# Reworked tail of the MLP pipeline: output layer spread over four PSUM quadrants, last-block layers reordered, final stores and relu split across engines

A Trainium2 kernel in raw Bass, reviewed for correctness before it was run.

## The reference

~~~python
import numpy as np
import jax
import jax.numpy as jnp
def _softmax(x, axis=-1):
    return jax.nn.softmax(x, axis=axis)
def _gelu(x):
    return jax.nn.gelu(x, approximate=True)
def _silu(x):
    return jax.nn.silu(x)
def _sigmoid(x):
    return jax.nn.sigmoid(x)
def _layernorm(x, axis=-1, eps=1e-05):
    m = jnp.mean(x, axis=axis, keepdims=True)
    v = jnp.var(x, axis=axis, keepdims=True)
    return (x - m) / jnp.sqrt(v + eps)
def _scatter_add(tgt, idx, src, axis=0):
    return tgt.at[idx].add(src)
def _segment_sum(src, seg, n):
    return jax.ops.segment_sum(src, seg, n)
kernel_name = 'mk_dlrm_tower_d1_rec_r8_2e50d0'
def setup_inputs(seed: int=0):
    np.random.seed(seed)
    _w = jnp.asarray
    def _rec_inputs():
        import jax
        import jax.numpy as jnp
        _tk = jax.random.key(seed)
        dense_ctx = jax.random.normal(jax.random.fold_in(_tk, 190), (2048, 16), jnp.float32)
        ids = jnp.stack([jax.random.randint(jax.random.fold_in(_tk, 200 + f), (2048,), 0, v, jnp.int32) for f, v in enumerate([1250, 12500, 1000, 1000, 1250, 1250, 1000, 1000, 1000, 125000, 12500, 12500, 1000, 12500, 1250, 12500, 1000, 1250, 1250, 1000, 12500, 1250, 1000, 12500, 1000, 12500, 1000])], axis=1)
        tbl_0 = 0.05 * jax.random.normal(jax.random.fold_in(_tk, 500 + 0), (1250, 128), jnp.float32)
        tbl_1 = 0.05 * jax.random.normal(jax.random.fold_in(_tk, 500 + 1), (12500, 128), jnp.float32)
        tbl_2 = 0.05 * jax.random.normal(jax.random.fold_in(_tk, 500 + 2), (1000, 128), jnp.float32)
        tbl_3 = 0.05 * jax.random.normal(jax.random.fold_in(_tk, 500 + 3), (1000, 128), jnp.float32)
        tbl_4 = 0.05 * jax.random.normal(jax.random.fold_in(_tk, 500 + 4), (1250, 128), jnp.float32)
        tbl_5 = 0.05 * jax.random.normal(jax.random.fold_in(_tk, 500 + 5), (1250, 128), jnp.float32)
        tbl_6 = 0.05 * jax.random.normal(jax.random.fold_in(_tk, 500 + 6), (1000, 128), jnp.float32)
        tbl_7 = 0.05 * jax.random.normal(jax.random.fold_in(_tk, 500 + 7), (1000, 128), jnp.float32)
        tbl_8 = 0.05 * jax.random.normal(jax.random.fold_in(_tk, 500 + 8), (1000, 128), jnp.float32)
        tbl_9 = 0.05 * jax.random.normal(jax.random.fold_in(_tk, 500 + 9), (125000, 128), jnp.float32)
        tbl_10 = 0.05 * jax.random.normal(jax.random.fold_in(_tk, 500 + 10), (12500, 128), jnp.float32)
        tbl_11 = 0.05 * jax.random.normal(jax.random.fold_in(_tk, 500 + 11), (12500, 128), jnp.float32)
        tbl_12 = 0.05 * jax.random.normal(jax.random.fold_in(_tk, 500 + 12), (1000, 128), jnp.float32)
        tbl_13 = 0.05 * jax.random.normal(jax.random.fold_in(_tk, 500 + 13), (12500, 128), jnp.float32)
        tbl_14 = 0.05 * jax.random.normal(jax.random.fold_in(_tk, 500 + 14), (1250, 128), jnp.float32)
        tbl_15 = 0.05 * jax.random.normal(jax.random.fold_in(_tk, 500 + 15), (12500, 128), jnp.float32)
        tbl_16 = 0.05 * jax.random.normal(jax.random.fold_in(_tk, 500 + 16), (1000, 128), jnp.float32)
        tbl_17 = 0.05 * jax.random.normal(jax.random.fold_in(_tk, 500 + 17), (1250, 128), jnp.float32)
        tbl_18 = 0.05 * jax.random.normal(jax.random.fold_in(_tk, 500 + 18), (1250, 128), jnp.float32)
        tbl_19 = 0.05 * jax.random.normal(jax.random.fold_in(_tk, 500 + 19), (1000, 128), jnp.float32)
        tbl_20 = 0.05 * jax.random.normal(jax.random.fold_in(_tk, 500 + 20), (12500, 128), jnp.float32)
        tbl_21 = 0.05 * jax.random.normal(jax.random.fold_in(_tk, 500 + 21), (1250, 128), jnp.float32)
        tbl_22 = 0.05 * jax.random.normal(jax.random.fold_in(_tk, 500 + 22), (1000, 128), jnp.float32)
        tbl_23 = 0.05 * jax.random.normal(jax.random.fold_in(_tk, 500 + 23), (12500, 128), jnp.float32)
        tbl_24 = 0.05 * jax.random.normal(jax.random.fold_in(_tk, 500 + 24), (1000, 128), jnp.float32)
        tbl_25 = 0.05 * jax.random.normal(jax.random.fold_in(_tk, 500 + 25), (12500, 128), jnp.float32)
        tbl_26 = 0.05 * jax.random.normal(jax.random.fold_in(_tk, 500 + 26), (1000, 128), jnp.float32)
        _rk = jax.random.fold_in(_tk, 7)
        W_top1 = 0.0521996 * jax.random.normal(jax.random.fold_in(_tk, 801), (367, 512), jnp.float32)
        W_top2 = 0.0441942 * jax.random.normal(jax.random.fold_in(_tk, 802), (512, 256), jnp.float32)
        W_top3 = 0.0625 * jax.random.normal(jax.random.fold_in(_tk, 803), (256, 1), jnp.float32)
        b_top1 = jnp.zeros((512,), jnp.float32)
        b_top2 = jnp.zeros((256,), jnp.float32)
        return (dense_ctx, ids, tbl_0, tbl_1, tbl_2, tbl_3, tbl_4, tbl_5, tbl_6, tbl_7, tbl_8, tbl_9, tbl_10, tbl_11, tbl_12, tbl_13, tbl_14, tbl_15, tbl_16, tbl_17, tbl_18, tbl_19, tbl_20, tbl_21, tbl_22, tbl_23, tbl_24, tbl_25, tbl_26, W_top1, b_top1, W_top2, b_top2, W_top3)
    dense_ctx, ids, tbl_0, tbl_1, tbl_2, tbl_3, tbl_4, tbl_5, tbl_6, tbl_7, tbl_8, tbl_9, tbl_10, tbl_11, tbl_12, tbl_13, tbl_14, tbl_15, tbl_16, tbl_17, tbl_18, tbl_19, tbl_20, tbl_21, tbl_22, tbl_23, tbl_24, tbl_25, tbl_26, W_top1, b_top1, W_top2, b_top2, W_top3 = _rec_inputs()
    def _L0_rec_setup():
        import jax, jax.numpy as jnp
        import numpy as np
        def _tri_indices(num_feas):
            return np.array([i * num_feas + j for j in range(1, num_feas) for i in range(j)], dtype=np.int32)
        key = jax.random.key(seed)
        batch, num_feas, embed_dim = (2048, 27, 128)
        inputs = jax.random.normal(key, (batch, num_feas, embed_dim), dtype=jnp.float32)
        return {'inputs': inputs, 'num_feas': num_feas}
    _L0_rec_all = _L0_rec_setup()
    _L0_rec_in = {k: v for k, v in _L0_rec_all.items() if k in ()}
    del _L0_rec_all
    return {'dense_ctx': dense_ctx, 'ids': ids, 'tbl_0': tbl_0, 'tbl_1': tbl_1, 'tbl_2': tbl_2, 'tbl_3': tbl_3, 'tbl_4': tbl_4, 'tbl_5': tbl_5, 'tbl_6': tbl_6, 'tbl_7': tbl_7, 'tbl_8': tbl_8, 'tbl_9': tbl_9, 'tbl_10': tbl_10, 'tbl_11': tbl_11, 'tbl_12': tbl_12, 'tbl_13': tbl_13, 'tbl_14': tbl_14, 'tbl_15': tbl_15, 'tbl_16': tbl_16, 'tbl_17': tbl_17, 'tbl_18': tbl_18, 'tbl_19': tbl_19, 'tbl_20': tbl_20, 'tbl_21': tbl_21, 'tbl_22': tbl_22, 'tbl_23': tbl_23, 'tbl_24': tbl_24, 'tbl_25': tbl_25, 'tbl_26': tbl_26, 'W_top1': W_top1, 'b_top1': b_top1, 'W_top2': W_top2, 'b_top2': b_top2, 'W_top3': W_top3}
def reference(dense_ctx, ids, tbl_0, tbl_1, tbl_2, tbl_3, tbl_4, tbl_5, tbl_6, tbl_7, tbl_8, tbl_9, tbl_10, tbl_11, tbl_12, tbl_13, tbl_14, tbl_15, tbl_16, tbl_17, tbl_18, tbl_19, tbl_20, tbl_21, tbl_22, tbl_23, tbl_24, tbl_25, tbl_26, W_top1, b_top1, W_top2, b_top2, W_top3):
    import jax
    import jax.numpy as jnp
    def _L0_rec_ref(inputs, num_feas):
        import jax, jax.numpy as jnp
        import numpy as np
        def _tri_indices(num_feas):
            return np.array([i * num_feas + j for j in range(1, num_feas) for i in range(j)], dtype=np.int32)
        dot = jnp.einsum('bnd,bmd->bnm', inputs, inputs)
        idx = jnp.asarray(_tri_indices(num_feas))
        flat = dot.reshape(inputs.shape[0], num_feas * num_feas)
        return flat[:, idx]
    e = jnp.stack([tbl_0[ids[:, 0]], tbl_1[ids[:, 1]], tbl_2[ids[:, 2]], tbl_3[ids[:, 3]], tbl_4[ids[:, 4]], tbl_5[ids[:, 5]], tbl_6[ids[:, 6]], tbl_7[ids[:, 7]], tbl_8[ids[:, 8]], tbl_9[ids[:, 9]], tbl_10[ids[:, 10]], tbl_11[ids[:, 11]], tbl_12[ids[:, 12]], tbl_13[ids[:, 13]], tbl_14[ids[:, 14]], tbl_15[ids[:, 15]], tbl_16[ids[:, 16]], tbl_17[ids[:, 17]], tbl_18[ids[:, 18]], tbl_19[ids[:, 19]], tbl_20[ids[:, 20]], tbl_21[ids[:, 21]], tbl_22[ids[:, 22]], tbl_23[ids[:, 23]], tbl_24[ids[:, 24]], tbl_25[ids[:, 25]], tbl_26[ids[:, 26]]], axis=1)
    z = _L0_rec_ref(e, 27)
    z = z.reshape(z.shape[0], -1)
    h = jnp.concatenate([z, dense_ctx], axis=1)
    h = jnp.maximum(h @ W_top1 + b_top1, 0.0)
    h = jnp.maximum(h @ W_top2 + b_top2, 0.0)
    y = h @ W_top3
    return y
_drawn_inputs = setup_inputs
def setup_inputs(seed=0):
    import zlib
    import numpy as np
    out = dict(_drawn_inputs(seed))
    spreads = {'b_top1': (0.0, 0.1), 'b_top2': (0.0, 0.1)}
    factors = {}
    for name, (base, spread) in spreads.items():
        noise = np.random.default_rng([zlib.crc32(name.encode()), seed]).standard_normal(out[name].shape)
        drawn = base * np.exp(spread * noise) if base else spread * noise
        out[name] = jnp.asarray(drawn.astype(out[name].dtype))
    for name, factor in factors.items():
        out[name] = (out[name] * factor).astype(out[name].dtype)
    return out
~~~

## The kernel before

This version passed the check below.

~~~python
import concourse.bass as bass
from concourse import mybir
from contextlib import ExitStack
P = 128
BATCH, D = 2048, 128
FEATURES = 27
DENSE = 16
ONEHOT = [2, 3, 6, 7, 8, 12, 16, 19, 22, 24, 26]
GATHERED = [f for f in range(FEATURES) if f not in ONEHOT]
NG, NO = len(GATHERED), len(ONEHOT)
NO_FIRST = 7
LATE = ONEHOT[NO_FIRST:]
DMA_RING = 4096
BLK = 256
BLOCKS = BATCH // BLK
TILES = BLK // P
NT = BATCH // P
QUAD = 4
NQ = BLK // QUAD
PAD = P // QUAD
VOCAB = 1000
CHUNKS = 8
VP = VOCAB // CHUNKS
PART = 2
PARTS = CHUNKS // PART
MASK_RING = 5
IDB_RING = 3
GROUP = 4
NGR = NG // GROUP
NGR_FIRST = NGR + len(LATE) // GROUP
SLOTS = GATHERED + ONEHOT
SLOT = FEATURES
RING = 5
def looked_up(b):
    return NO if b > 0 else NO_FIRST
def pairs(b):
    return (looked_up(b) + 1) // 2
def lookup(b, f):
    return f if b == 0 else NO_FIRST + NO * (b - 1) + f
def pair(b, v):
    return v if b == 0 else pairs(0) + pairs(1) * (b - 1) + v
def groups(t):
    return NGR if t >= TILES else NGR_FIRST
def group(t, g):
    return NGR_FIRST * min(t, TILES) + NGR * max(t - TILES, 0) + g
def group_slot(g):
    return GROUP * g if g < NGR else NG + NO_FIRST
UNIT_Q = 8
UNITS = NQ // UNIT_Q
UNITS_TILE = UNITS // TILES
H1, H2 = 512, 256
M1, M2 = H1 // P, H2 // P
MLP_STEPS = M1 + M2 + 1
MLP_FREED = M2 + 1
STRIDE = FEATURES + 1
KMAX = 13
I_CHUNKS = [(0, 9), (9, 18), (18, 26)]
DENSE_HALF = DENSE // 2
DENSE_AT = 9 * KMAX
FAR_AT = 8 * KMAX
BIAS_AT = FAR_AT + 13
K_ROWS = [DENSE_AT + DENSE_HALF, DENSE_AT + DENSE_HALF, BIAS_AT + 1]
PARTS_UNTIL = [6, 12, 18, 24, 29, 34, 39, NO * PARTS]
SPLIT_Z_AT, LAYER1_AT, SPLIT_H1_AT, LAYER2_AT, LAYER3_AT = 3, (3, 4, 5, 6), (5, 7), 7, 0
GROUPS_AT = {0: [0], 1: [1], 2: [2], 3: [3, 4]}
FIRST_GROUPS_AT = {1: 0, 2: 1, 3: 2, 5: 3, 6: 4}
def unit_parts(u):
    return [(k // PARTS, k % PARTS) for k in range(PARTS_UNTIL[u - 1] if u > 0 else 0, PARTS_UNTIL[u])]
def build(nc, ids_gather, ids_onehot, dense, tables, w1, b1, w2, b2, w3, y):
    f32, f32r, i32 = mybir.dt.float32, mybir.dt.float32r, mybir.dt.int32
    ALU = mybir.AluOpType
    ACT = mybir.ActivationFunctionType
    dots_dram = nc.dram_tensor("dots_dram", (BLOCKS, P, FEATURES * NQ), f32).ap()
    with ExitStack() as ctx:
        def sb(name, shape, dt):
            return ctx.enter_context(nc.sbuf_tensor(name, shape, dt))
        def pb(name, shape):
            return ctx.enter_context(nc.psum_tensor(name, shape, f32))
        def sem(name):
            return ctx.enter_context(nc.semaphore(name))
        tab_hi = sb("tab_hi", [P, NO, CHUNKS, D], f32r)
        tab_lo = sb("tab_lo", [P, NO, CHUNKS, D], f32r)
        emb = sb("emb", [P, 2, BLK * SLOT], f32)
        rows = sb("rows", [P, RING, GROUP, D], f32)
        idx = sb("idx", [P, group(NT, 0) * GROUP], i32)
        idb = sb("idb", [P, IDB_RING, BLK], i32)
        mask = sb("mask", [P, MASK_RING, PART, BLK], f32r)
        dots = sb("dots", [P, 2, FEATURES * NQ], f32)
        zT = sb("zT", [P, 3, BLK], f32)
        z_hi = sb("z_hi", [P, 3, BLK], f32r)
        z_lo = sb("z_lo", [P, 3, BLK], f32r)
        w1_hi = sb("w1_hi", [P, 3, H1], f32r)
        w1_lo = sb("w1_lo", [P, 3, H1], f32r)
        w2_hi = sb("w2_hi", [P, M1, H2], f32r)
        w2_lo = sb("w2_lo", [P, M1, H2], f32r)
        w3_sb = sb("w3_sb", [P, M2], f32)
        b2_sb = sb("b2_sb", [P, M2], f32)
        h1_hi = sb("h1_hi", [P, M1, BLK], f32r)
        h1_lo = sb("h1_lo", [P, M1, BLK], f32r)
        h2 = sb("h2", [P, M2, BLK], f32)
        ident = sb("ident", [P, P], f32)
        cmp_i = sb("cmp_i", [P, CHUNKS], i32)
        cmp = sb("cmp", [P, CHUNKS], f32)
        STAGES = 6
        staged = [emb[0:VP, 1, k * CHUNKS * D:(k + 1) * CHUNKS * D] for k in range(STAGES)]
        w1_staged = dots[:, 1, 0:3 * H1].rearrange("p (c n) -> p c n", c=3)
        w2_staged = [zT[:, c, :] for c in range(3)] + [h2[:, 0, :]]
        samples = [emb[:, k, :].rearrange("p (b s) -> p b s", s=SLOT) for k in range(2)]
        y_sb = h2[0:1, 0, :]
        tile_ps = pb("tile_ps", [P, 2, 512])
        onehot_ps = pb("onehot_ps", [P, 2, 512])
        dots_ps = pb("dots_ps", [P, 2, 512])
        mlp_ps = pb("mlp_ps", [P, 2, 512])
        idx_in = sem("idx_in")
        table_in = [sem(f"table_in{f}") for f in range(NO)]
        idb_in = [sem(f"idb_in{k}") for k in range(IDB_RING)]
        w1_in = sem("w1_in")
        weights_in = sem("weights_in")
        gathered = [sem(f"gathered{k}") for k in range(RING)]
        ident_zeroed = sem("ident_zeroed")
        ident_ready = sem("ident_ready")
        cmp_iota = sem("cmp_iota")
        cmp_ready = sem("cmp_ready")
        hi_ready = sem("hi_ready")
        lo_ready = sem("lo_ready")
        dots_ps_zero = sem("dots_ps_zero")
        mask_ready = sem("mask_ready")
        mask_used = sem("mask_used")
        tile_ps_full = sem("tile_ps_full")
        tile_ps_empty = sem("tile_ps_empty")
        onehot_ps_empty = sem("onehot_ps_empty")
        dots_ps_full = sem("dots_ps_full")
        dots_ps_empty = sem("dots_ps_empty")
        mlp_ps_full = sem("mlp_ps_full")
        mlp_ps_empty = sem("mlp_ps_empty")
        dots_out = [sem(f"dots_out{k}") for k in range(2)]
        last_out = [sem(f"last_out{q}") for q in range(TILES)]
        z_in = [sem(f"z_in{c}") for c in range(3)]
        last_z_in = [sem(f"last_z_in{c}") for c in range(3)]
        dense_in = sem("dense_in")
        z_hi_ready = sem("z_hi_ready")
        z_split = sem("z_split")
        w1_hi_ready = sem("w1_hi_ready")
        w1_lo_ready = sem("w1_lo_ready")
        w2_hi_ready = sem("w2_hi_ready")
        w2_lo_ready = sem("w2_lo_ready")
        ones_ready = sem("ones_ready")
        h1_hi_ready = sem("h1_hi_ready")
        h1_split = sem("h1_split")
        y_out = sem("y_out")
        block = ctx.enter_context(nc.Block())
        LAST = BLOCKS - 1
        @block.sync
        def _(sp):
            def load_idb(b, f):
                n = lookup(b, f)
                if n >= IDB_RING:
                    sp.wait_ge(mask_ready, PARTS * (n - IDB_RING + 1))
                sp.dma_start(idb[:, n % IDB_RING, :],
                             ids_onehot[f:f + 1, b * BLK:(b + 1) * BLK].broadcast_to([P, BLK])
                             ).then_inc(idb_in[n % IDB_RING], 16)
            def load_table(f):
                if f >= STAGES:
                    sp.wait_ge(lo_ready, f - STAGES + 1)
                for a, z in ((0, 112), (112, VP)):
                    sp.dma_start(staged[f % STAGES][a:z, :],
                                 tables[ONEHOT[f]].rearrange("(p c) d -> p (c d)", c=CHUNKS)[a:z, :]
                                 ).then_inc(table_in[f], 16)
            def load_weights():
                row = 0
                for c, rows_in in enumerate(K_ROWS[:2] + [BIAS_AT]):
                    sp.dma_start(w1_staged[0:rows_in, c, :], w1[row:row + rows_in, :]).then_inc(w1_in, 16)
                    row += rows_in
                sp.dma_start(w1_staged[BIAS_AT:BIAS_AT + 1, 2, :], b1).then_inc(w1_in, 16)
                for c in range(M1):
                    sp.dma_start(w2_staged[c], w2[c * P:(c + 1) * P, :]).then_inc(weights_in, 16)
                sp.dma_start(w3_sb[:, :], w3).then_inc(weights_in, 16)
                sp.dma_start(b2_sb[:, :], b2).then_inc(weights_in, 16)
            def load_dense(b):
                if b == 0:
                    sp.wait_ge(ones_ready, 1)
                else:
                    sp.wait_ge(z_split, 3 * b)
                sp.dma_start(zT[DENSE_AT:DENSE_AT + DENSE_HALF, 0:2, :],
                             dense[:, b * BLK:(b + 1) * BLK].rearrange("(c p) x -> p c x", c=2)
                             ).then_inc(dense_in, 16)
            def store_dots(b, at, src, ng, landed):
                for s in range(QUAD):
                    dst = bass.AP(dots_dram.tensor, b * P * FEATURES * NQ + at + s * ng,
                                  [[FEATURES * QUAD * ng, PAD], [QUAD * ng, FEATURES], [1, ng]])
                    sp.dma_start(dst, src[PAD * s:PAD * (s + 1), :].rearrange("p (j g) -> p j g", g=ng)
                                 ).then_inc(landed, 16)
            def load_z(b, at, cols, ng, arrived):
                row, first = QUAD * ng, b * P * FEATURES * NQ + at
                for c, (a, z) in enumerate(I_CHUNKS):
                    src = bass.AP(dots_dram.tensor, first + (STRIDE * a + 1) * row,
                                  [[row, KMAX], [STRIDE * row, z - a], [1, row]])
                    sp.dma_start(zT[0:(z - a) * KMAX, c, cols], src).then_inc(arrived[c], 16)
                src = bass.AP(dots_dram.tensor, first + (KMAX + 1) * row, [[STRIDE * row, 13], [1, row]])
                sp.dma_start(zT[FAR_AT:FAR_AT + 13, 2, cols], src).then_inc(arrived[2], 16)
            def store_y(b):
                sp.wait_ge(mlp_ps_empty, MLP_FREED * (b + 1))
                sp.dma_start(y[0:1, b * BLK:(b + 1) * BLK], y_sb).then_inc(y_out, 16)
            sp.dma_start(idx[:, :], ids_gather).then_inc(idx_in, 16)
            for f in range(IDB_RING):
                load_idb(0, f)
                load_table(f)
            for f in range(IDB_RING, NO_FIRST):
                load_table(f)
                load_idb(0, f)
            for f in range(NO_FIRST, NO):
                load_table(f)
                if f - NO_FIRST < IDB_RING:
                    load_idb(1, f - NO_FIRST)
            load_weights()
            for b in range(BLOCKS):
                if b > 0:
                    sp.wait_ge(dots_ps_empty, UNITS * b)
                    store_dots(b - 1, 0, dots[:, (b - 1) % 2, :], NQ, dots_out[(b - 1) % 2])
                if b < LAST:
                    load_idb(b + 1, IDB_RING)
                if b > 0:
                    load_dense(b - 1)
                    sp.wait_ge(dots_out[(b - 1) % 2], 16 * QUAD * ((b - 1) // 2 + 1))
                    load_z(b - 1, 0, slice(0, BLK), NQ, z_in)
                if b < LAST:
                    load_idb(b + 1, IDB_RING + 1)
                if b >= 2:
                    store_y(b - 2)
                if b < LAST:
                    for f in range(IDB_RING + 2, NO):
                        load_idb(b + 1, f)
                if b + 2 < BLOCKS:
                    for f in range(IDB_RING):
                        load_idb(b + 2, f)
            half = FEATURES * NQ // TILES
            for q in range(TILES):
                sp.wait_ge(dots_ps_empty, UNITS * LAST + UNITS_TILE * (q + 1))
                store_dots(LAST, q * P * half, dots[:, LAST % 2, q * half:(q + 1) * half], NQ // TILES,
                           last_out[q])
            load_dense(LAST)
            for q in range(TILES):
                sp.wait_ge(last_out[q], 16 * QUAD)
                load_z(LAST, q * P * half, slice(q * P, (q + 1) * P), NQ // TILES,
                       z_in if q == 0 else last_z_in)
            store_y(LAST - 1)
            sp.wait_ge(y_out, 16 * LAST)
            store_y(LAST)
            sp.wait_ge(y_out, 16 * BLOCKS)
        @block.gpsimd
        def _(pool):
            nc.gpsimd.iota(cmp_i[:, :], pattern=[[1, CHUNKS]], base=0, channel_multiplier=CHUNKS
                           ).then_inc(cmp_iota, 1)
            nc.gpsimd.memset(ident[:, :], 0.0).then_inc(ident_zeroed, 1)
            pool.wait_ge(ident_zeroed, 1)
            nc.gpsimd.affine_select(out=ident[:, :], in_=ident[:, :], compare_op=ALU.not_equal, fill=1.0,
                                    base=0, pattern=[[-1, P]], channel_multiplier=1).then_inc(ident_ready, 1)
            pool.wait_ge(ident_ready, 1)
            pool.wait_ge(idx_in, 16)
            for t in range(NT):
                for g in range(groups(t)):
                    n = group(t, g)
                    if n >= RING:
                        pool.wait_ge(tile_ps_full, n - RING + 1)
                    for i in range(GROUP):
                        feature, at = SLOTS[group_slot(g) + i], GROUP * n + i
                        nc.gpsimd.indirect_dma_start(
                            rows[:, n % RING, i, :], None, tables[feature][:, :],
                            bass.IndirectOffsetOnAxis(idx[:, at:at + 1], 0)
                            ).then_inc(gathered[n % RING], 16)
        @block.scalar
        def _(act):
            def split_hi(f):
                act.wait_ge(table_in[f], 32)
                nc.scalar.copy(tab_hi[0:VP, f, :, :].rearrange("p c d -> p (c d)"), staged[f % STAGES]
                               ).then_inc(hi_ready, 1)
            def empty_onehot(b, v):
                a, z = 2 * v, min(2 * v + 2, looked_up(b))
                act.wait_ge(mask_used, PARTS * lookup(b, z))
                nc.scalar.copy(samples[b % 2][:, :, NG + a:NG + z],
                               onehot_ps[:, pair(b, v) % 2, 0:(z - a) * BLK].rearrange(
                                   "p (k b) -> p b k", k=z - a)
                               ).then_inc(onehot_ps_empty, 1)
            def empty_group(t, g):
                b, q, at = t // TILES, t % TILES, group_slot(g)
                n = group(t, g)
                act.wait_ge(tile_ps_full, n + 1)
                nc.scalar.copy(samples[b % 2][:, q * P:(q + 1) * P, at:at + GROUP],
                               tile_ps[:, n % 2, :].rearrange("p (k b) -> p b k", k=GROUP)
                               ).then_inc(tile_ps_empty, 1)
            def empty_dots(b, u):
                act.wait_ge(dots_ps_full, UNITS * b + u + 1)
                if u == 0 and b == 1:
                    act.wait_ge(w1_lo_ready, 1)
                if u == 0 and b >= 2:
                    act.wait_ge(dots_out[b % 2], 16 * QUAD * (b // 2))
                if b < LAST:
                    dst = dots[:, b % 2, :].rearrange("p (j g) -> p j g", g=NQ)
                    at = u * UNIT_Q
                else:
                    q = u // UNITS_TILE
                    dst = dots[:, b % 2, :].rearrange("p (q j g) -> p q j g", q=TILES, j=FEATURES)[:, q]
                    at = u % UNITS_TILE * UNIT_Q
                nc.scalar.copy(dst[:, :, at:at + UNIT_Q],
                               dots_ps[:, u % 2, 0:UNIT_Q * FEATURES].rearrange("p (c j) -> p j c", c=UNIT_Q)
                               ).then_inc(dots_ps_empty, 1)
            def relu1(b, k):
                act.wait_ge(mlp_ps_full, MLP_STEPS * b + 2 * k + 2)
                nc.scalar.activation(h1_hi[:, 2 * k:2 * k + 2, :].rearrange("p m b -> p (m b)"),
                                     mlp_ps[:, k, :], ACT.Relu).then_inc(h1_hi_ready, 1)
            def relu2(b):
                if b > 0:
                    act.wait_ge(y_out, 16 * b)
                for m in range(M2):
                    act.wait_ge(mlp_ps_full, MLP_STEPS * b + M1 + m + 1)
                    nc.scalar.activation(h2[:, m, :], mlp_ps[:, m, 0:BLK], ACT.Relu, bias=b2_sb[:, m:m + 1]
                                         ).then_inc(mlp_ps_empty, 1)
            def empty_y(b):
                act.wait_ge(mlp_ps_full, MLP_STEPS * (b + 1))
                if b < LAST:
                    dst = y_sb.rearrange("p (g s) -> p g s", s=QUAD)
                    src = mlp_ps[0:1, 0, 0:BLK].rearrange("p (s g) -> p g s", s=QUAD)
                else:
                    dst = y_sb.rearrange("p (q g s) -> p q g s", q=TILES, s=QUAD)
                    src = mlp_ps[0:1, 0, 0:BLK].rearrange("p (q s g) -> p q g s", q=TILES, s=QUAD)
                nc.scalar.copy(dst, src).then_inc(mlp_ps_empty, 1)
            def split_w1_hi():
                act.wait_ge(w1_in, 16 * 4)
                for c in range(3):
                    moved = nc.scalar.copy(w1_hi[0:K_ROWS[c], c, :], w1_staged[0:K_ROWS[c], c, :])
                moved.then_inc(w1_hi_ready, 1)
            def split_w2_hi():
                act.wait_ge(weights_in, 16 * (M1 + 2))
                for c in range(M1):
                    moved = nc.scalar.copy(w2_hi[:, c, :], w2_staged[c])
                moved.then_inc(w2_hi_ready, 1)
            split_hi(0)
            split_hi(1)
            for f in range(NO_FIRST):
                split_hi(f + 2)
                if f % 2 == 1 or f == NO_FIRST - 1:
                    empty_onehot(0, f // 2)
                if f in FIRST_GROUPS_AT:
                    empty_group(0, FIRST_GROUPS_AT[f])
            for f in range(NO_FIRST + 2, NO):
                split_hi(f)
            for b in range(BLOCKS):
                for u in range(UNITS):
                    t = TILES * b + u // UNITS_TILE + 1
                    for g in GROUPS_AT[u % UNITS_TILE]:
                        if t < NT and g < groups(t):
                            if t == TILES and g == 0:
                                act.wait_ge(lo_ready, NO)
                            empty_group(t, g)
                    empty_dots(b, u)
                    if b < LAST:
                        for f, h in unit_parts(u):
                            if h == PARTS - 1 and (f % 2 == 1 or f == NO - 1):
                                if b == 0 and f == 1:
                                    act.wait_ge(lo_ready, NO)
                                empty_onehot(b + 1, f // 2)
                    if b == 0 and u == 4:
                        split_w1_hi()
                    if b == 0 and u == 5:
                        split_w2_hi()
                    if b > 1 and u == LAYER3_AT:
                        empty_y(b - 2)
                    if 0 < b < LAST:
                        for k in range(M1 // 2):
                            if u == LAYER1_AT[2 * k + 1]:
                                relu1(b - 1, k)
                        if u == LAYER2_AT:
                            relu2(b - 1)
            for b in (LAST - 1, LAST):
                for k in range(M1 // 2):
                    relu1(b, k)
                relu2(b)
                empty_y(b)
        @block.vector
        def _(dve):
            def masks(b, f, h):
                k = lookup(b, f)
                if h == 0:
                    dve.wait_ge(idb_in[k % IDB_RING], 16 * (k // IDB_RING + 1))
                n = PARTS * k + h
                if n >= MASK_RING:
                    dve.wait_ge(mask_used, n - MASK_RING + 1)
                for c in range(PART):
                    at = h * PART + c
                    made = nc.vector.tensor_scalar(mask[0:VP, n % MASK_RING, c, :],
                                                   idb[0:VP, k % IDB_RING, :],
                                                   cmp[0:VP, at:at + 1], None, ALU.is_equal)
                made.then_inc(mask_ready, 1)
            def split_lo(f):
                dve.wait_ge(hi_ready, f + 1)
                nc.vector.tensor_tensor(
                    tab_lo[0:VP, f, :, :].rearrange("p c d -> p (c d)"), staged[f % STAGES],
                    tab_hi[0:VP, f, :, :].rearrange("p c d -> p (c d)").bitcast(f32),
                    ALU.subtract).then_inc(lo_ready, 1)
            def split_w1_lo():
                dve.wait_ge(w1_hi_ready, 1)
                for c in range(3):
                    made = nc.vector.tensor_tensor(w1_lo[0:K_ROWS[c], c, :], w1_staged[0:K_ROWS[c], c, :],
                                                   w1_hi[0:K_ROWS[c], c, :].bitcast(f32), ALU.subtract)
                made.then_inc(w1_lo_ready, 1)
            def split_w2_lo():
                dve.wait_ge(w2_hi_ready, 1)
                for c in range(M1):
                    made = nc.vector.tensor_tensor(w2_lo[:, c, :], w2_staged[c],
                                                   w2_hi[:, c, :].bitcast(f32), ALU.subtract)
                made.then_inc(w2_lo_ready, 1)
                dve.wait_ge(w2_lo_ready, 1)
                nc.vector.memset(zT[BIAS_AT // 32 * 32:P, 2, :], 1.0).then_inc(ones_ready, 1)
            def split_z(b, c):
                if c == 0:
                    dve.wait_ge(dense_in, 16 * (b + 1))
                dve.wait_ge(z_in[c], (32 if c == 2 else 16) * (b + 1))
                if b == LAST:
                    dve.wait_ge(last_z_in[c], 32 if c == 2 else 16)
                nc.vector.tensor_copy(z_hi[0:K_ROWS[c], c, :], zT[0:K_ROWS[c], c, :]
                                      ).then_inc(z_hi_ready, 1)
                dve.wait_ge(z_hi_ready, 3 * b + c + 1)
                nc.vector.tensor_tensor(z_lo[0:K_ROWS[c], c, :], zT[0:K_ROWS[c], c, :],
                                        z_hi[0:K_ROWS[c], c, :].bitcast(f32), ALU.subtract
                                        ).then_inc(z_split, 1)
            def split_h1(b, k):
                dve.wait_ge(h1_hi_ready, M1 // 2 * b + k + 1)
                lo, hi = [x[:, 2 * k:2 * k + 2, :].rearrange("p m b -> p (m b)") for x in (h1_lo, h1_hi)]
                nc.vector.scalar_tensor_tensor(lo, mlp_ps[:, k, :], 0.0, hi.bitcast(f32), ALU.max,
                                               ALU.subtract).then_inc(h1_split, 1)
            dve.wait_ge(cmp_iota, 1)
            nc.vector.tensor_copy(cmp[:, :], cmp_i[:, :]).then_inc(cmp_ready, 1)
            nc.vector.memset(dots_ps[:, :, :], 0.0).then_inc(dots_ps_zero, 1)
            dve.wait_ge(cmp_ready, 1)
            for f in range(NO_FIRST):
                for h in range(PARTS):
                    if f == 0 and h == PARTS - 1:
                        split_lo(0)
                    if h == PARTS - 1:
                        split_lo(f + 1)
                    masks(0, f, h)
            for b in range(BLOCKS):
                for u in range(UNITS):
                    if b < LAST:
                        for i, (f, h) in enumerate(unit_parts(u)):
                            masks(b + 1, f, h)
                            if b == 0 and h == PARTS - 1 and NO_FIRST + 1 + f < NO:
                                split_lo(NO_FIRST + 1 + f)
                            if b > 0 and u == SPLIT_Z_AT and i % 2 == 1:
                                split_z(b - 1, i // 2)
                            if b > 0 and i == 1 and u in SPLIT_H1_AT:
                                split_h1(b - 1, SPLIT_H1_AT.index(u))
                    if b == 0 and u == 4:
                        split_w1_lo()
                    if b == 0 and u == 5:
                        split_w2_lo()
            for b in (LAST - 1, LAST):
                for c in range(3):
                    split_z(b, c)
                for k in range(M1 // 2):
                    split_h1(b, k)
        @block.tensor
        def _(pe):
            def onehot(b, f, h):
                n = pair(b, f // 2)
                if f % 2 == 0 and h == 0 and n >= 2:
                    pe.wait_ge(onehot_ps_empty, n - 1)
                if b == 0 and h == 0:
                    pe.wait_ge(lo_ready, f + 1)
                if b == 1 and h == 0 and f >= NO_FIRST:
                    pe.wait_ge(lo_ready, f + 1)
                out = onehot_ps[:, n % 2, f % 2 * BLK:(f % 2 + 1) * BLK]
                k = PARTS * lookup(b, f) + h
                pe.wait_ge(mask_ready, k + 1)
                for c in range(PART):
                    at = h * PART + c
                    nc.tensor.matmul(out, tab_hi[0:VP, f, at, :], mask[0:VP, k % MASK_RING, c, :],
                                     start=(at == 0), stop=False)
                    done = nc.tensor.matmul(out, tab_lo[0:VP, f, at, :], mask[0:VP, k % MASK_RING, c, :],
                                            start=False, stop=(at == CHUNKS - 1))
                done.then_inc(mask_used, 1)
            def tile_group(t, g):
                n = group(t, g)
                if n >= 2:
                    pe.wait_ge(tile_ps_empty, n - 1)
                pe.wait_ge(gathered[n % RING], 16 * GROUP * (n // RING + 1))
                for i in range(GROUP):
                    done = nc.tensor.transpose(tile_ps[:, n % 2, i * P:(i + 1) * P], rows[:, n % RING, i, :],
                                               ident[:, :])
                done.then_inc(tile_ps_full, 1)
            def dot_unit(b, u):
                n = UNITS * b + u
                if n >= 2:
                    pe.wait_ge(dots_ps_empty, n - 1)
                if u % UNITS_TILE == 0:
                    pe.wait_ge(tile_ps_empty, group(TILES * b + u // UNITS_TILE + 1, 0))
                    pe.wait_ge(onehot_ps_empty, pair(b + 1, 0))
                for i in range(UNIT_Q):
                    for s in range(QUAD):
                        sample = samples[b % 2][:, (u * UNIT_Q + i) * QUAD + s, 0:FEATURES]
                        done = nc.tensor.matmul(
                            dots_ps[PAD * s:PAD * s + FEATURES, u % 2, i * FEATURES:(i + 1) * FEATURES],
                            sample, sample, start=True, stop=True)
                done.then_inc(dots_ps_full, 1)
            def product(out, w_hi, w_lo, x_hi, x_lo, first, last):
                nc.tensor.matmul(out, w_hi, x_hi, start=first, stop=False)
                nc.tensor.matmul(out, w_lo, x_hi, start=False, stop=False)
                return nc.tensor.matmul(out, w_hi, x_lo, start=False, stop=last)
            def layer1(b, m):
                if m == 0 and b > 0:
                    pe.wait_ge(mlp_ps_empty, MLP_FREED * b)
                if m == 0 and b == 0:
                    pe.wait_ge(w1_lo_ready, 1)
                for c in range(3):
                    if m == 0:
                        pe.wait_ge(z_split, 3 * b + c + 1)
                    k, cols = K_ROWS[c], slice(m * P, (m + 1) * P)
                    done = product(mlp_ps[:, m // 2, m % 2 * BLK:(m % 2 + 1) * BLK],
                                   w1_hi[0:k, c, cols], w1_lo[0:k, c, cols],
                                   z_hi[0:k, c, :], z_lo[0:k, c, :], c == 0, c == 2)
                done.then_inc(mlp_ps_full, 1)
            def layer2(b):
                if b == 0:
                    pe.wait_ge(w2_lo_ready, 1)
                for m in range(M2):
                    for c in range(M1):
                        if m == 0 and c % 2 == 0:
                            pe.wait_ge(h1_split, M1 // 2 * b + c // 2 + 1)
                        cols = slice(m * P, (m + 1) * P)
                        done = product(mlp_ps[:, m, 0:BLK], w2_hi[:, c, cols], w2_lo[:, c, cols],
                                       h1_hi[:, c, :], h1_lo[:, c, :], c == 0, c == M1 - 1)
                    done.then_inc(mlp_ps_full, 1)
            def layer3(b):
                if b == 0:
                    pe.wait_ge(weights_in, 16 * (M1 + 2))
                for c in range(M2):
                    pe.wait_ge(mlp_ps_empty, MLP_FREED * b + c + 1)
                    done = nc.tensor.matmul(mlp_ps[0:1, 0, 0:BLK], w3_sb[:, c:c + 1], h2[:, c, :],
                                            start=(c == 0), stop=(c == M2 - 1))
                done.then_inc(mlp_ps_full, 1)
            pe.wait_ge(ident_ready, 1)
            for f in range(NO_FIRST):
                for h in range(PARTS):
                    onehot(0, f, h)
                if f in FIRST_GROUPS_AT:
                    tile_group(0, FIRST_GROUPS_AT[f])
            pe.wait_ge(dots_ps_zero, 1)
            for b in range(BLOCKS):
                for u in range(UNITS):
                    t = TILES * b + u // UNITS_TILE + 1
                    for g in GROUPS_AT[u % UNITS_TILE]:
                        if t < NT and g < groups(t):
                            tile_group(t, g)
                    dot_unit(b, u)
                    if b < LAST:
                        for f, h in unit_parts(u):
                            onehot(b + 1, f, h)
                    if b > 1 and u == LAYER3_AT:
                        layer3(b - 2)
                    if 0 < b < LAST:
                        if u in LAYER1_AT:
                            layer1(b - 1, LAYER1_AT.index(u))
                        if u == LAYER2_AT:
                            layer2(b - 1)
            for b in (LAST - 1, LAST):
                for m in range(M1):
                    layer1(b, m)
                layer2(b)
                layer3(b)
def pair_column(a, c):
    i, j = min(a, c), max(a, c)
    return j * (j - 1) // 2 + i
def layer1_rows():
    pairs = FEATURES * (FEATURES - 1) // 2
    def pair(row):
        return pair_column(SLOTS[row // FEATURES], SLOTS[row % FEATURES])
    order = []
    for c, (a, z) in enumerate(I_CHUNKS):
        order += [pair(STRIDE * i + k) for k in range(1, KMAX + 1) for i in range(a, z)]
        if c < 2:
            order += [pairs + c * DENSE_HALF + i for i in range(DENSE_HALF)]
    order += [pair(STRIDE * i + KMAX + 1) for i in range(13)]
    return order
def kernel(**inputs):
    import numpy as _np
    import concourse.bacc as _bacc
    from concourse import mybir as _mybir
    from concourse.bass_utils import run_bass_kernel_spmd as _run
    nc = _bacc.Bacc("TRN2", target_bir_lowering=False, num_devices=1,
                    dynamic_dma_scratch_size=DMA_RING)
    ids = _np.asarray(inputs["ids"])
    dense = _np.asarray(inputs["dense_ctx"])
    split = (BLOCKS - 1) * BLK
    arrays = {
        "ids_gather": _np.stack([ids[t * P:(t + 1) * P, SLOTS[group_slot(g) + i]] for t in range(NT)
                                 for g in range(groups(t)) for i in range(GROUP)], axis=1),
        "ids_onehot": ids[:, ONEHOT].T,
        "dense": _np.concatenate([
            dense[:split].reshape(BLOCKS - 1, NQ, QUAD, DENSE).transpose(3, 0, 2, 1).reshape(DENSE, -1),
            dense[split:].reshape(TILES, NQ // TILES, QUAD, DENSE).transpose(3, 0, 2, 1).reshape(DENSE, -1),
        ], axis=1),
        "w1": _np.asarray(inputs["W_top1"])[layer1_rows(), :],
        "b1": _np.asarray(inputs["b_top1"]).reshape(1, H1),
        "w2": _np.asarray(inputs["W_top2"]),
        "b2": _np.asarray(inputs["b_top2"]).reshape(M2, P).T,
        "w3": _np.asarray(inputs["W_top3"]).reshape(M2, P).T,
    }
    for f in range(FEATURES):
        arrays[f"tbl_{f}"] = _np.asarray(inputs[f"tbl_{f}"])
    arrays = {k: _np.ascontiguousarray(v) for k, v in arrays.items()}
    aps = {k: nc.dram_tensor(k, v.shape, _mybir.dt.from_np(v.dtype), kind="ExternalInput").ap()
           for k, v in arrays.items()}
    y = nc.dram_tensor("y", (1, BATCH), _mybir.dt.float32, kind="ExternalOutput").ap()
    build(nc, aps["ids_gather"], aps["ids_onehot"], aps["dense"], [aps[f"tbl_{f}"] for f in range(FEATURES)],
          aps["w1"], aps["b1"], aps["w2"], aps["b2"], aps["w3"], y)
    r = _run(nc, [arrays], core_ids=[0])
    return r.results[0]["y"].reshape(BATCH, 1)
~~~

## The change

The change shortens the end of the kernel and makes each block's output step cheaper. Layer 3 now writes four 64-column rows, one per PSUM quadrant, with the sample order undone by the moving operand's access pattern, so emptying and storing y work on short rows. The MLP of the last three blocks is rescheduled around the last block's dot units. The last block's layers 1 and 2 run chunk-outer over separate banks, borrowing the idle `onehot_ps`. The final dots stores are shared between the SP and ACT queues, and the final layer-2 relu between ACT and DVE.

~~~diff
--- before.py
+++ after.py
@@ -61,8 +61,10 @@
 BIAS_AT = FAR_AT + 13
 K_ROWS = [DENSE_AT + DENSE_HALF, DENSE_AT + DENSE_HALF, BIAS_AT + 1]
 PARTS_UNTIL = [6, 12, 18, 24, 29, 34, 39, NO * PARTS]
 SPLIT_Z_AT, LAYER1_AT, SPLIT_H1_AT, LAYER2_AT, LAYER3_AT = 3, (3, 4, 5, 6), (5, 7), 7, 0
+LATE_LAYER2_AT, LATE_LAYER3_AT = 4, 5
+LATE_LAYER1_AT = 6
 GROUPS_AT = {0: [0], 1: [1], 2: [2], 3: [3, 4]}
 FIRST_GROUPS_AT = {1: 0, 2: 1, 3: 2, 5: 3, 6: 4}
 def unit_parts(u):
     return [(k // PARTS, k % PARTS) for k in range(PARTS_UNTIL[u - 1] if u > 0 else 0, PARTS_UNTIL[u])]
@@ -105,9 +107,10 @@
         staged = [emb[0:VP, 1, k * CHUNKS * D:(k + 1) * CHUNKS * D] for k in range(STAGES)]
         w1_staged = dots[:, 1, 0:3 * H1].rearrange("p (c n) -> p c n", c=3)
         w2_staged = [zT[:, c, :] for c in range(3)] + [h2[:, 0, :]]
         samples = [emb[:, k, :].rearrange("p (b s) -> p b s", s=SLOT) for k in range(2)]
-        y_sb = h2[0:1, 0, :]
+        Y_ROWS, Y_COLS = PAD * (QUAD - 1) + 1, BLK // QUAD
+        y_sb = h2[0:Y_ROWS, 0, 0:Y_COLS]
         tile_ps = pb("tile_ps", [P, 2, 512])
         onehot_ps = pb("onehot_ps", [P, 2, 512])
         dots_ps = pb("dots_ps", [P, 2, 512])
         mlp_ps = pb("mlp_ps", [P, 2, 512])
@@ -149,8 +152,21 @@
         h1_split = sem("h1_split")
         y_out = sem("y_out")
         block = ctx.enter_context(nc.Block())
         LAST = BLOCKS - 1
+        LAST_HALF = FEATURES * NQ // TILES
+        def dots_store(b, at, src, ng, s):
+            dst = bass.AP(dots_dram.tensor, b * P * FEATURES * NQ + at + s * ng,
+                          [[FEATURES * QUAD * ng, PAD], [QUAD * ng, FEATURES], [1, ng]])
+            return dst, src[PAD * s:PAD * (s + 1), :].rearrange("p (j g) -> p j g", g=ng)
+        def layer1_halves(b):
+            if b < LAST:
+                return [[mlp_ps[:, k, i * BLK:(i + 1) * BLK] for i in range(2)] for k in range(M1 // 2)]
+            return [[ps[:, i, 0:BLK] for i in range(2)] for ps in (mlp_ps, onehot_ps)]
+        def layer1_half(b, k):
+            if b < LAST:
+                return mlp_ps[:, k, :].rearrange("p (m b) -> p m b", m=2)
+            return (mlp_ps, onehot_ps)[k][:, :, 0:BLK]
         @block.sync
         def _(sp):
             def load_idb(b, f):
                 n = lookup(b, f)
@@ -183,14 +199,11 @@
                     sp.wait_ge(z_split, 3 * b)
                 sp.dma_start(zT[DENSE_AT:DENSE_AT + DENSE_HALF, 0:2, :],
                              dense[:, b * BLK:(b + 1) * BLK].rearrange("(c p) x -> p c x", c=2)
                              ).then_inc(dense_in, 16)
-            def store_dots(b, at, src, ng, landed):
-                for s in range(QUAD):
-                    dst = bass.AP(dots_dram.tensor, b * P * FEATURES * NQ + at + s * ng,
-                                  [[FEATURES * QUAD * ng, PAD], [QUAD * ng, FEATURES], [1, ng]])
-                    sp.dma_start(dst, src[PAD * s:PAD * (s + 1), :].rearrange("p (j g) -> p j g", g=ng)
-                                 ).then_inc(landed, 16)
+            def store_dots(b, at, src, ng, landed, samples_of_quad=range(QUAD)):
+                for s in samples_of_quad:
+                    sp.dma_start(*dots_store(b, at, src, ng, s)).then_inc(landed, 16)
             def load_z(b, at, cols, ng, arrived):
                 row, first = QUAD * ng, b * P * FEATURES * NQ + at
                 for c, (a, z) in enumerate(I_CHUNKS):
                     src = bass.AP(dots_dram.tensor, first + (STRIDE * a + 1) * row,
@@ -199,9 +212,10 @@
                 src = bass.AP(dots_dram.tensor, first + (KMAX + 1) * row, [[STRIDE * row, 13], [1, row]])
                 sp.dma_start(zT[FAR_AT:FAR_AT + 13, 2, cols], src).then_inc(arrived[2], 16)
             def store_y(b):
                 sp.wait_ge(mlp_ps_empty, MLP_FREED * (b + 1))
-                sp.dma_start(y[0:1, b * BLK:(b + 1) * BLK], y_sb).then_inc(y_out, 16)
+                sp.dma_start(y[0:1, b * BLK:(b + 1) * BLK].rearrange("o (q n) -> (o q) n", q=QUAD),
+                             h2[0:Y_ROWS:PAD, 0, 0:Y_COLS]).then_inc(y_out, 16)
             sp.dma_start(idx[:, :], ids_gather).then_inc(idx_in, 16)
             for f in range(IDB_RING):
                 load_idb(0, f)
                 load_table(f)
@@ -224,26 +238,27 @@
                     sp.wait_ge(dots_out[(b - 1) % 2], 16 * QUAD * ((b - 1) // 2 + 1))
                     load_z(b - 1, 0, slice(0, BLK), NQ, z_in)
                 if b < LAST:
                     load_idb(b + 1, IDB_RING + 1)
-                if b >= 2:
+                if 2 <= b < LAST:
                     store_y(b - 2)
                 if b < LAST:
                     for f in range(IDB_RING + 2, NO):
                         load_idb(b + 1, f)
                 if b + 2 < BLOCKS:
                     for f in range(IDB_RING):
                         load_idb(b + 2, f)
-            half = FEATURES * NQ // TILES
             for q in range(TILES):
                 sp.wait_ge(dots_ps_empty, UNITS * LAST + UNITS_TILE * (q + 1))
-                store_dots(LAST, q * P * half, dots[:, LAST % 2, q * half:(q + 1) * half], NQ // TILES,
-                           last_out[q])
-            load_dense(LAST)
-            for q in range(TILES):
+                store_dots(LAST, q * P * LAST_HALF, dots[:, LAST % 2, q * LAST_HALF:(q + 1) * LAST_HALF],
+                           NQ // TILES, last_out[q], range(QUAD) if q == 0 else range(QUAD // 2))
+                if q == 0:
+                    load_dense(LAST)
                 sp.wait_ge(last_out[q], 16 * QUAD)
-                load_z(LAST, q * P * half, slice(q * P, (q + 1) * P), NQ // TILES,
+                load_z(LAST, q * P * LAST_HALF, slice(q * P, (q + 1) * P), NQ // TILES,
                        z_in if q == 0 else last_z_in)
+                if q == 0:
+                    store_y(LAST - 2)
             store_y(LAST - 1)
             sp.wait_ge(y_out, 16 * LAST)
             store_y(LAST)
             sp.wait_ge(y_out, 16 * BLOCKS)
@@ -305,26 +320,20 @@
                                dots_ps[:, u % 2, 0:UNIT_Q * FEATURES].rearrange("p (c j) -> p j c", c=UNIT_Q)
                                ).then_inc(dots_ps_empty, 1)
             def relu1(b, k):
                 act.wait_ge(mlp_ps_full, MLP_STEPS * b + 2 * k + 2)
-                nc.scalar.activation(h1_hi[:, 2 * k:2 * k + 2, :].rearrange("p m b -> p (m b)"),
-                                     mlp_ps[:, k, :], ACT.Relu).then_inc(h1_hi_ready, 1)
+                nc.scalar.activation(h1_hi[:, 2 * k:2 * k + 2, :], layer1_half(b, k), ACT.Relu
+                                     ).then_inc(h1_hi_ready, 1)
             def relu2(b):
                 if b > 0:
                     act.wait_ge(y_out, 16 * b)
-                for m in range(M2):
+                for m in range(M2 if b < LAST else M2 - 1):
                     act.wait_ge(mlp_ps_full, MLP_STEPS * b + M1 + m + 1)
                     nc.scalar.activation(h2[:, m, :], mlp_ps[:, m, 0:BLK], ACT.Relu, bias=b2_sb[:, m:m + 1]
                                          ).then_inc(mlp_ps_empty, 1)
             def empty_y(b):
                 act.wait_ge(mlp_ps_full, MLP_STEPS * (b + 1))
-                if b < LAST:
-                    dst = y_sb.rearrange("p (g s) -> p g s", s=QUAD)
-                    src = mlp_ps[0:1, 0, 0:BLK].rearrange("p (s g) -> p g s", s=QUAD)
-                else:
-                    dst = y_sb.rearrange("p (q g s) -> p q g s", q=TILES, s=QUAD)
-                    src = mlp_ps[0:1, 0, 0:BLK].rearrange("p (q s g) -> p q g s", q=TILES, s=QUAD)
-                nc.scalar.copy(dst, src).then_inc(mlp_ps_empty, 1)
+                nc.scalar.copy(y_sb, mlp_ps[0:Y_ROWS, 0, 0:Y_COLS]).then_inc(mlp_ps_empty, 1)
             def split_w1_hi():
                 act.wait_ge(w1_in, 16 * 4)
                 for c in range(3):
                     moved = nc.scalar.copy(w1_hi[0:K_ROWS[c], c, :], w1_staged[0:K_ROWS[c], c, :])
@@ -362,16 +371,24 @@
                     if b == 0 and u == 4:
                         split_w1_hi()
                     if b == 0 and u == 5:
                         split_w2_hi()
-                    if b > 1 and u == LAYER3_AT:
+                    if 1 < b < LAST and u == LAYER3_AT:
+                        empty_y(b - 2)
+                    if b == LAST and u == LATE_LAYER2_AT:
+                        relu2(b - 2)
+                    if b == LAST and u == LATE_LAYER3_AT:
                         empty_y(b - 2)
                     if 0 < b < LAST:
                         for k in range(M1 // 2):
                             if u == LAYER1_AT[2 * k + 1]:
                                 relu1(b - 1, k)
-                        if u == LAYER2_AT:
+                        if u == LAYER2_AT and b < LAST - 1:
                             relu2(b - 1)
+            act.wait_ge(dots_ps_empty, UNITS * BLOCKS)
+            for s in range(QUAD // 2, QUAD):
+                act.dma_start(*dots_store(LAST, (TILES - 1) * P * LAST_HALF, dots[:, LAST % 2, (TILES - 1) * LAST_HALF:],
+                                          NQ // TILES, s)).then_inc(last_out[TILES - 1], 16)
             for b in (LAST - 1, LAST):
                 for k in range(M1 // 2):
                     relu1(b, k)
                 relu2(b)
@@ -424,11 +441,15 @@
                                         z_hi[0:K_ROWS[c], c, :].bitcast(f32), ALU.subtract
                                         ).then_inc(z_split, 1)
             def split_h1(b, k):
                 dve.wait_ge(h1_hi_ready, M1 // 2 * b + k + 1)
-                lo, hi = [x[:, 2 * k:2 * k + 2, :].rearrange("p m b -> p (m b)") for x in (h1_lo, h1_hi)]
-                nc.vector.scalar_tensor_tensor(lo, mlp_ps[:, k, :], 0.0, hi.bitcast(f32), ALU.max,
+                lo, hi = [x[:, 2 * k:2 * k + 2, :] for x in (h1_lo, h1_hi)]
+                nc.vector.scalar_tensor_tensor(lo, layer1_half(b, k), 0.0, hi.bitcast(f32), ALU.max,
                                                ALU.subtract).then_inc(h1_split, 1)
+            def relu2_half():
+                dve.wait_ge(mlp_ps_full, MLP_STEPS * LAST + M1 + M2)
+                nc.vector.tensor_scalar(h2[:, 1, :], mlp_ps[:, 1, 0:BLK], b2_sb[:, 1:2], 0.0, ALU.add, ALU.max
+                                        ).then_inc(mlp_ps_empty, 1)
             dve.wait_ge(cmp_iota, 1)
             nc.vector.tensor_copy(cmp[:, :], cmp_i[:, :]).then_inc(cmp_ready, 1)
             nc.vector.memset(dots_ps[:, :, :], 0.0).then_inc(dots_ps_zero, 1)
             dve.wait_ge(cmp_ready, 1)
@@ -458,8 +479,9 @@
                 for c in range(3):
                     split_z(b, c)
                 for k in range(M1 // 2):
                     split_h1(b, k)
+            relu2_half()
         @block.tensor
         def _(pe):
             def onehot(b, f, h):
                 n = pair(b, f // 2)
@@ -514,9 +536,9 @@
                 for c in range(3):
                     if m == 0:
                         pe.wait_ge(z_split, 3 * b + c + 1)
                     k, cols = K_ROWS[c], slice(m * P, (m + 1) * P)
-                    done = product(mlp_ps[:, m // 2, m % 2 * BLK:(m % 2 + 1) * BLK],
+                    done = product(layer1_halves(b)[m // 2][m % 2],
                                    w1_hi[0:k, c, cols], w1_lo[0:k, c, cols],
                                    z_hi[0:k, c, :], z_lo[0:k, c, :], c == 0, c == 2)
                 done.then_inc(mlp_ps_full, 1)
             def layer2(b):
@@ -532,13 +554,40 @@
                     done.then_inc(mlp_ps_full, 1)
             def layer3(b):
                 if b == 0:
                     pe.wait_ge(weights_in, 16 * (M1 + 2))
+                pe.wait_ge(mlp_ps_empty, MLP_FREED * b + M2)
                 for c in range(M2):
-                    pe.wait_ge(mlp_ps_empty, MLP_FREED * b + c + 1)
-                    done = nc.tensor.matmul(mlp_ps[0:1, 0, 0:BLK], w3_sb[:, c:c + 1], h2[:, c, :],
-                                            start=(c == 0), stop=(c == M2 - 1))
+                    for q in range(QUAD):
+                        if b < LAST:
+                            at = q * NQ // QUAD
+                            x = h2[:, c, :].rearrange("p (s g) -> p g s", s=QUAD)[:, at:at + NQ // QUAD, :]
+                        else:
+                            at = q % 2 * NQ // QUAD
+                            x = h2[:, c, q // 2 * P:(q // 2 + 1) * P].rearrange(
+                                "p (s g) -> p g s", s=QUAD)[:, at:at + NQ // QUAD, :]
+                        done = nc.tensor.matmul(mlp_ps[PAD * q:PAD * q + 1, 0, 0:Y_COLS], w3_sb[:, c:c + 1], x,
+                                                start=(c == 0), stop=(c == M2 - 1))
                 done.then_inc(mlp_ps_full, 1)
+            def last_layers():
+                pe.wait_ge(mlp_ps_empty, MLP_FREED * LAST)
+                for c in range(3):
+                    pe.wait_ge(z_split, 3 * LAST + c + 1)
+                    for m in range(M1):
+                        k, cols = K_ROWS[c], slice(m * P, (m + 1) * P)
+                        done = product(layer1_halves(LAST)[m // 2][m % 2], w1_hi[0:k, c, cols], w1_lo[0:k, c, cols],
+                                       z_hi[0:k, c, :], z_lo[0:k, c, :], c == 0, c == 2)
+                        if c == 2:
+                            done.then_inc(mlp_ps_full, 1)
+                for c in range(M1):
+                    if c % 2 == 0:
+                        pe.wait_ge(h1_split, M1 // 2 * LAST + c // 2 + 1)
+                    for m in range(M2):
+                        cols = slice(m * P, (m + 1) * P)
+                        done = product(mlp_ps[:, m, 0:BLK], w2_hi[:, c, cols], w2_lo[:, c, cols],
+                                       h1_hi[:, c, :], h1_lo[:, c, :], c == 0, c == M1 - 1)
+                        if c == M1 - 1:
+                            done.then_inc(mlp_ps_full, 1)
             pe.wait_ge(ident_ready, 1)
             for f in range(NO_FIRST):
                 for h in range(PARTS):
                     onehot(0, f, h)
@@ -554,20 +603,28 @@
                     dot_unit(b, u)
                     if b < LAST:
                         for f, h in unit_parts(u):
                             onehot(b + 1, f, h)
-                    if b > 1 and u == LAYER3_AT:
+                    if 1 < b < LAST and u == LAYER3_AT:
                         layer3(b - 2)
+                    if b == LAST and u == LATE_LAYER2_AT:
+                        layer2(b - 2)
+                    if b == LAST and u == LATE_LAYER3_AT:
+                        layer3(b - 2)
+                    if b == LAST and u == LATE_LAYER1_AT:
+                        for m in range(M1 // 2):
+                            layer1(b - 1, m)
                     if 0 < b < LAST:
                         if u in LAYER1_AT:
                             layer1(b - 1, LAYER1_AT.index(u))
-                        if u == LAYER2_AT:
+                        if u == LAYER2_AT and b < LAST - 1:
                             layer2(b - 1)
-            for b in (LAST - 1, LAST):
-                for m in range(M1):
-                    layer1(b, m)
-                layer2(b)
-                layer3(b)
+            for m in range(M1 // 2, M1):
+                layer1(LAST - 1, m)
+            layer2(LAST - 1)
+            layer3(LAST - 1)
+            last_layers()
+            layer3(LAST)
 def pair_column(a, c):
     i, j = min(a, c), max(a, c)
     return j * (j - 1) // 2 + i
 def layer1_rows():
~~~

## The check

The check is the build for the chip, then a run in the instruction-level simulator with its race detector on. The run must end, and the outputs must be finite and agree with the reference within bounds. The ways it can end:

A. it passes
B. a data race: two accesses to the same memory (SBUF, PSUM or DRAM) that nothing orders, a PSUM bank conflict among them
C. a semaphore race: a wait that different increments can meet, or an increment or clear that is not ordered with a wait and can change what the wait sees
D. deadlock or hang: instructions wait on each other for ever, whether the build finds the cycle, the simulator stops, or the run times out
E. NaN or inf turns up in an output or on the way
F. wrong values: finite, but they differ from the reference by more than the check allows
G. a read of memory that was never written or still holds another tile's data, or an access out of bounds
H. the build refuses the kernel: no space, an operand or instruction that the hardware rules do not allow, or a check of the builder such as low-precision accumulation
I. the chip stops the program with an error

## The review, before the run

**Output layer and y order.** For `b < LAST`, columns of h2 are `(s g)`, sample 4g+s. The view `"p (s g) -> p g s"` cut at `q*NQ//QUAD` = 16q yields sample 64q+4g'+s, so row q, column n is sample 64q+n. In the last block the tile is `q // 2` and `at` is 0 or 16, which gives 128(q//2)+64(q%2)+4g'+s, the same order. `store_y` sends partitions 0, 32, 64 and 96 to four 64-element runs. Correct.

Four accumulation groups are open in bank 0 at once, but in different quadrants. The Trainium skill's PSUM page says `first_mm` clears bits only in the bank × quadrants written, so `start=(c == 0)` at one q leaves the others alone.

`empty_y` reads rows 0..96, and 93 of them are not layer 3's. They hold finite layer-2 output (m=0 wrote all 128 rows, columns 0:256). `empty_dots` already reads unwritten pad rows this way. Only the four useful rows leave SBUF.

**`mlp_ps_empty`, now with two producers.** Three increments per block give 21 after block 6. In block 7, ACT adds one (`range(M2 if b < LAST else M2 - 1)`), DVE one, and `empty_y` one: 24. `layer3` now waits once, for `MLP_FREED * b + M2` = 23, which needs both; nothing waits for 22. DVE's increment follows `mlp_ps_full` 55, which follows PE's wait for 21, so it cannot stand in for an earlier one.

**`mlp_ps_full`.** Seven per block, order kept: layer2(5) at b=7 u=4 (40, 41), layer3(5) at u=5 (42), layer1(6,0..1) at u=6 (43, 44), the rest after the loop (45..49). `last_layers` gives 50..53, then 54 and 55; layer3 gives 56. `relu1`, `relu2`, `relu2_half` and `empty_y` wait for matching values.

**PSUM reuse in `last_layers`.** Layer 1's four interleaved groups have four banks. `onehot_ps` is free: `dot_unit(7,0)` waited for all 46 empties. Layer 2 overwrites `mlp_ps` after `h1_split` 15, when both ACT and DVE have read both banks; k=1 reads `onehot_ps` meanwhile. ACT's read of bank 0 after 54 coincides with PE only in bank 1.

**SBUF reuse.**
- `split_z(7)` follows `split_h1(6,1)`, hence layer1(6,3).
- `relu1(7,0)` follows layer2(6) through PE order.
- DVE's write to `h2[:, 1, :]` follows layer3(6), and y uses only `h2[:, 0]`.
- `b2_sb` reaches DVE through `w2_hi_ready`.
- `load_dense(7)` and `load_z(7, 0)` follow `z_split` 21.

**Stores.** `last_out[1]` gets 32 from SP and 32 from ACT, and SP waits for 64. ACT waits for its own copies (`dots_ps_empty`, 64). `dots_store` has the old addresses. `y_out` stays serial: `relu2(6)` needs 96, and store_y(5) is issued before SP's q=1 wait.

**Deadlock.** ACT at u=4 waits for layer2(5), which needs only `h1_split` 11 and 12 from block 6; its `y_out` 80 comes from SP at b=6. PE at u=6 needs `mlp_ps_empty` 18 (ACT u=5) and `split_z(6)`, fed by SP's b=7 loads. SP's q=1 wait needs ACT's DMAs, issued before ACT's tail relus. No cycle.

**Shapes and numerics.** 3-D relu and split operands agree at [128,2,256]. DVE's add-then-max equals the biased relu.

**Least trust.** The new output path's operand forms: a [1,64] output against a [128,16,4] moving view, `"o (q n) -> (o q) n"` merging a size-1 dim of stride 2048, and a partition-strided DMA source. Element counts agree, dim 0 alone carries the partitions, and a size-1 dim can merge with any stride, so a refusal is unlikely.

A 0.81, B 0.03, C 0.04, D 0.02, E 0.01, F 0.03, G 0.02, H 0.03, I 0.01.

Forecast: A.

## The result

The version passed the check. It also gave the right result on a Trainium2 chip.

## Which parts matter

Each of these was run through the same check:

- the change without its part at lines 187 to 228 (from `def store_dots(b, at, src, ng, landed):`) of the kernel before: was refused by the build ("AssertionError: in_.size() = 6208, out.size() = 256 in_.shape = (97, 64), out.shape = (1, 256) /   line 673, in kernel: build(nc, aps["ids_gather"], aps["ids_onehot"], aps["dense"], [aps[f"tbl_{f}"] for f in range(FEATURES)], /   line 169, in build: @block.sync")
- the change without its part at lines 320 to 374 (from `if b < LAST:`) of the kernel before: was refused by the build ("AssertionError: tensor_copy partition size mismatch: AP[0] has 97 partitions, AP[1] has 1 partitions /   line 669, in kernel: build(nc, aps["ids_gather"], aps["ids_onehot"], aps["dense"], [aps[f"tbl_{f}"] for f in range(FEATURES)], /   line 286, in build: @block.scalar")
- the change without its part at lines 536 to 569 (from `for c in range(M2):`) of the kernel before: deadlocked ("DeadlockException: Deadlock detected! / simulate(): machine quiescent with 22 timeline(s) still parked — deadlock: /   core 0 I-1673: parked on SemWait { wait: SyncWait { sync_type: semaphore, id: 131, ant_name: Some("tile_ps_full"), wait_mode: sem_ge_imm, wait_value: Some(64), wait_reg: None }, receive_overhead_ns: 8 }")

## Why

**The schedule is kept in step on both engines.** In block 7, PE runs dot_unit(7,4), layer2(5), dot_unit(7,5), layer3(5), dot_unit(7,6), then layer1(6,0..1). ACT mirrors this with `if b == LAST and u == LATE_LAYER2_AT:` and the branch after it. `relu2(5)` at u=4 waits for `mlp_ps_full` 40 and 41. `layer3(5)` at u=5 waits for `mlp_ps_empty` 17. `layer1(6,0)` waits for 18, which `empty_y(5)` gives at u=5.

The run without the PE part (536 to 569) decides this point. There PE keeps layer3(5) at u=0, after dot_unit(7,0), where the old wait asks for 16. Only 15 have been given, because ACT's `relu2(5)` now comes at u=4. Before u=4, ACT reaches `empty_group(15,1)` at u=1, which is group 63 and waits for `tile_ps_full` 64. That is the printed parked wait, and no other instruction waits for `tile_ps_full` 64. Its increment belongs to PE's tile_group(15,1), behind the stuck layer3(5). PE's side is counted from the code and does not appear in the printed record.

**Interleaved layer-1 groups in `last_layers`.** With `c` outside `m`, four accumulation groups are open at once. `return [[ps[:, i, 0:BLK] for i in range(2)] for ps in (mlp_ps, onehot_ps)]` gives each its own bank. With the two-per-bank layout used for earlier blocks, the second `start` in a bank would clear the first group's written-bits. On a chip, its next chunk would then overwrite its partial sum, giving wrong finite values (not run). `onehot_ps` is free because `pe.wait_ge(onehot_ps_empty, pair(b + 1, 0))` at b=7 waits for all 46 empties.

**Four layer-3 rows in one bank.** They start at `PAD * q`, that is 0, 32, 64 and 96, one per quadrant. The Trainium skill's PSUM page limits the clearing to the bank and the quadrants written. On a chip, four groups placed in different columns of one quadrant, each with its own `start`, would all but the last have lost their c=0 terms (not run). `empty_y` copies 97 rows. The other rows hold finite layer-2 values, and the store takes only `h2[0:Y_ROWS:PAD, 0, 0:Y_COLS]`.

**Two engines on `mlp_ps_empty`.** For the last block's layer-2 relu ACT and DVE each give one. `pe.wait_ge(mlp_ps_empty, MLP_FREED * b + M2)` waits for 23, which needs both. The old per-`c` wait for 22 could have been met by either engine's half (not run on its own).

**Two queues on `last_out[1]`.** SP and ACT give 32 each, and SP waits for `16 * QUAD` = 64. ACT's copies stand before its tail relus. Placed after `relu1(7,·)` they would close a cycle: the relu needs layer 1, which needs the last `load_z`, which needs those stores (not run).

**Buffers reused.** `relu1(6,0)` overwrites `h1_hi` after `mlp_ps_full` 44, which follows layer2(5) in PE order. `split_z(7)` follows layer1(6,3) through `h1_hi_ready` 14. `relu2(6)` needs `y_out` 96, and `store_y(LAST - 2)` is issued before SP's q=1 waits.

**What the evidence does not settle.** The two build refusals show only that the 97-row `y_sb` must be matched by its store (6208 elements against 256) and by its copy (97 partitions against 1). They say nothing about ordering. The bank layout, the wait for 23, the place of ACT's stores and the split stores were not varied one at a time.

## On a chip

A run on a Trainium2 chip also gave the right result. A pass in the simulator alone would rest on its race detector and its model of the written-bits for what the engines do on PSUM: per the Trainium skill's PSUM page, the chip does not arbitrate a same-bank, same-quadrant access by two engines and does not guard the written-bits rules. How often the chip run was repeated is not shown.

## The review in hindsight

The forecast was right. The deciding steps were the counts for the tail: `mlp_ps_full` 40 to 56 in the new PE order, `mlp_ps_empty` 21 to 24 with "nothing waits for 22", and one bank for each interleaved layer-1 group. Its deadlock walk named the pairing of ACT at u=4 with layer2(5), and the run without PE's part deadlocked over that schedule.

One statement was loose. The review said "`empty_dots` already reads unwritten pad rows this way". Those rows had been zeroed by `nc.vector.memset(dots_ps[:, :, :], 0.0)`, so they were not a precedent for reading unwritten PSUM. The safety of `empty_y` rests on its other sentence, that layer 2 had written all 128 rows. The review also passed over `relu1(6,0)` overwriting `h1_hi` after the delayed layer2(5), which PE order protects. The operand forms it trusted least were accepted by the build.

## What to carry to other kernels

When a step moves to a later trip on one engine, move its partner on every other engine in the same edit, and place both in code order: here moving ACT's half without PE's deadlocked on a semaphore of another pipeline. When a loop is turned so that several accumulation groups, each with its own `start`, are open together, check that no two share a PSUM bank and quadrant. When a staging view changes its partition count and its number of elements, its copy and its store must change with it, as the two build refusals show.
